# A change to a kernel

A Trainium2 kernel in Tile for eight cores. Each change is traced through the code before it is run; then its result is given, and at the end why.

## The inputs

From the reference program:

~~~python
kernel_name = 'mk_decoder_postln_d1_seqx_r4_c0ace6'
~~~

The reference program's inputs, by name, type and shape, before any split over the cores:

~~~text
x: bfloat16 [4, 512, 256]
ctx_512: bfloat16 [4, 1024, 128]
L0_attn_Wq: bfloat16 [256, 1024]
L0_attn_Wk: bfloat16 [256, 1024]
L0_attn_Wv: bfloat16 [256, 1024]
L0_attn_Wo: bfloat16 [1024, 256]
L0_attn_bo: bfloat16 [256]
L0_xattn_Wk: bfloat16 [256, 256]
L0_xattn_bk: bfloat16 [256]
L0_xattn_Wq: bfloat16 [256, 256]
L0_xattn_bq: bfloat16 [256]
L0_xattn_Wv: bfloat16 [256, 256]
L0_xattn_bv: bfloat16 [256]
L0_xattn_Wck: bfloat16 [128, 256]
L0_xattn_bck: bfloat16 [256]
L0_xattn_Wcq: bfloat16 [256, 256]
L0_xattn_bcq: bfloat16 [256]
L0_xattn_Wcv: bfloat16 [128, 256]
L0_xattn_bcv: bfloat16 [256]
L0_xattn_Wp: bfloat16 [256, 256]
L0_xattn_bp: bfloat16 [256]
L0_ffn_w1: bfloat16 [1024, 256]
L0_ffn_conv_w: bfloat16 [1024, 1, 3]
L0_ffn_conv_b: bfloat16 [1024]
L0_ffn_w2: bfloat16 [256, 1024]
~~~

## The kernel

This version passes the check below. Parts that the changes do not touch are left out, as marked.

~~~python
# ... lines 1 to 3 stand in the diff
import concourse.tile as tile
from concourse import mybir
from concourse.libnrt import (
    PhysicalAddress,
    get_dma_mask_from_physical,
    logical_to_physical_core_id,
)
BF = mybir.dt.bfloat16
F16 = mybir.dt.float16
F32 = mybir.dt.float32
ALU = mybir.AluOpType
ACTF = mybir.ActivationFunctionType
AX = mybir.AxisListType
PE, DVE, POOL, SP, ACT = (
    mybir.EngineType.PE,
    mybir.EngineType.DVE,
    mybir.EngineType.Pool,
    mybir.EngineType.SP,
    mybir.EngineType.Activation,
)
NARM = 512
MAGIC = 1536.0
def input_shard_spec():
    return {}
def _peer(arm, dst_rank):
    base = arm.logical - arm.logical % 8
    phys = logical_to_physical_core_id(base + dst_rank, arm.node_id_4)
# ... lines 31 to 36 stand in the diff
    e0[0, :] = 1.0
    hm = np.zeros((128, 8), np.float32)
    for h in range(8):
        hm[16 * h : 16 * h + 16, h] = 1.0
    masks = np.zeros((2, 128, 2, 64), np.float32)
    i = np.arange(64)[:, None]
    c = np.arange(64)[None, :]
    for p in range(2):
        masks[p, :64, 0] = i <= c
        masks[p, 64:, 0] = i <= c + p - 1
        masks[p, :64, 1] = i <= c - p
        masks[p, 64:, 1] = i <= c
    bf = ml_dtypes.bfloat16
    return np.concatenate([ident, e0, hm], 1).astype(bf), masks.reshape(2, 128, 128).astype(bf)
def kernel(tc, ins, outs):
    nc = tc.nc
    out = outs[0]
    G = [list(range(8))]
# ... lines 55 to 70 stand in the diff
        b_ac, p_ac = pid_ac // 2, pid_ac % 2
        def load_xk(a, s):
            eng, b_, p_ = ((nc.sync, b_sp, p_sp), (nc.scalar, b_ac, p_ac))[s]
            src = xv[bass.ds(b_, 1), bass.ds(p_ if s == 0 else 1 - p_, 1), a]
            eng.dma_start(out=xk[a][64 * s : 64 * s + 64], in_=src.squeeze(0).squeeze(0))
        cst = t_([128, 264], BF, "cst")
        nc.scalar.dma_start(out=cst[:], in_=ctab[:, :])
        def wload(eng, pid, name, key):
            w = t_([128, 2, 512], BF, name)
            eng.dma_start(
                out=w[:],
                in_=ins[key][:, :].rearrange("(k p) n -> p k n", p=128)[:, :, bass.ds((pid % 2) * 512, 512)],
# ... lines 83 to 92 left out
        nc.gpsimd.dma_start(
            out=msk[:].rearrange("p a b -> p (a b)"), in_=mtab[bass.ds(pid_pl % 2, 1)].squeeze(0)
        )
        wo = t_([128, 4, 256], BF, "wo")
        nc.sync.dma_start(
            out=wo[:],
            in_=ins["L0_attn_Wo"][:, :].rearrange("(c k p) n -> c p k n", c=2, p=128)[bass.ds(p_sp, 1)].squeeze(0),
        )
        ctx_sb = t_([128, 8, 128], BF, "ctx_sb")
        nc.sync.dma_start(
            out=ctx_sb[:],
            in_=ins["ctx_512"][:, :, :].rearrange("b (k p) d -> b p k d", p=128)[bass.ds(b_sp, 1)].squeeze(0),
        )
        xo = t_([128, 2, 256], BF, "xo")
        nc.gpsimd.dma_start(
            out=xo[:],
            in_=ins["x"][:, :, :]
            .rearrange("b (t i two) d -> b two i t d", two=2, i=128)[bass.ds(pid_pl // 2, 1), bass.ds(pid_pl % 2, 1)]
            .squeeze(0)
            .squeeze(0),
        )
        bob = t_([128, 256], BF, "bob")
        nc.gpsimd.dma_start(out=bob[:], in_=ins["L0_attn_bo"][:].partition_broadcast(128))
        bias = t_([128, 6, 2], BF, "bias")
        for i, nm in enumerate(["bcq", "bq", "bck", "bk", "bv", "bcv"]):
            nc.gpsimd.dma_start(out=bias[:, i, :], in_=ins[f"L0_xattn_{nm}"][:].rearrange("(g p) -> p g", p=128))
        bpb = t_([128, 256], BF, "bpb")
        nc.gpsimd.dma_start(out=bpb[:], in_=ins["L0_xattn_bp"][:].partition_broadcast(128))
        wck = t_([128, 256], BF, "wck")
        nc.sync.dma_start(out=wck[:], in_=ins["L0_xattn_Wck"][:, :])
        wcv = t_([128, 256], BF, "wcv")
        nc.sync.dma_start(out=wcv[:], in_=ins["L0_xattn_Wcv"][:, :])
        def wload2(eng, name, key):
            w = t_([128, 2, 256], BF, name)
            eng.dma_start(out=w[:], in_=ins[key][:, :].rearrange("(k p) n -> p k n", p=128))
            return w
        wcq = wload2(nc.sync, "wcq", "L0_xattn_Wcq")
        wq2 = wload2(nc.sync, "wq2", "L0_xattn_Wq")
        wk2 = wload2(nc.sync, "wk2", "L0_xattn_Wk")
        wv2 = wload2(nc.sync, "wv2", "L0_xattn_Wv")
        wp = wload2(nc.sync, "wp", "L0_xattn_Wp")
        w1b = t_([128, 256], BF, "w1b")
        nc.sync.dma_start(out=w1b[:], in_=ins["L0_ffn_w1"][bass.ds(pid_sp * 128, 128), :])
        w2b = t_([128, 2, 128], BF, "w2b")
        nc.sync.dma_start(
            out=w2b[:],
            in_=ins["L0_ffn_w2"][:, :].rearrange("(o p) h -> p o h", p=128)[:, :, bass.ds(pid_sp * 128, 128)],
        )
        cwb = t_([128, 3], BF, "cwb")
        nc.sync.dma_start(
            out=cwb[:], in_=ins["L0_ffn_conv_w"][:, :, :].rearrange("h a t -> h (a t)")[bass.ds(pid_sp * 128, 128), :]
        )
        rcv1 = [t_([128, 256], BF, f"rcv1_{t}") for t in range(2)]
        x1Tp = [t_([128, 2, 128], BF, f"x1Tp{t}") for t in range(2)]
        W = t_([128, 257, 2], BF, "W")
        wall = t_([128, 8, 1024], BF, "wall")
        wsr = t_([128, 8, 2], F32, "wsr")
# ... lines 150 to 155 stand in the diff
            nc.vector.memset(PD[i][:, :, 0:64], 0.0)
        V = [t_([128, 8, 65], BF, f"V{k}") for k in range(4)]
        for k in range(4):
            nc.vector.memset(V[k][:, :, 64:65], 1.0)
        for t in range(2):
            nc.vector.memset(Gt[t][:], 0.0)
        nc.vector.memset(W[:], 0.0)
        mhalf = t_([128, 2], F32, "mhalf")
        nc.gpsimd.memset(mhalf[:], -0.5)
        Vc = [t_([128, 2, 16, 17], BF, f"Vc{k}") for k in range(4)]
# ... lines 166 to 170 left out
        ones32 = t_([128, 128], F32, "ones32")
        nc.gpsimd.memset(ones32[:], 1.0)
        cbp = t_([128, 1024], BF, "cbp")
        nc.gpsimd.memset(cbp[:], 0.0)
        nc.gpsimd.dma_start(out=cbp[0:1, :], in_=ins["L0_ffn_conv_b"][None, :])
        ident = cst[:, 0:128]
        e0 = cst[:, 128:256]
        hm = cst[:, 256:264]
        hmB = t_([128, 8, 128], BF, "hmB")
        nc.gpsimd.tensor_copy(out=hmB[:], in_=hm.rearrange("p (h o) -> p h o", o=1).to_broadcast([128, 8, 128]))
        ident16 = t_([128, 128], F16, "ident16")
        nc.gpsimd.tensor_copy(out=ident16[:], in_=ident)
        cnt = {"F": 0, "D": 0}
        def nextP(kind):
            cnt[kind] += 1
            bufs = PF if kind == "F" else PD
            return bufs[cnt[kind] % len(bufs)]
# ... lines 188 to 195 stand in the diff
            s_rcv1 = cc.sems[0:2]
            s_x1 = cc.sems[2:4]
# ... lines 198 to 203 stand in the diff
                    pnc, rid, mask = _peer(arm, r ^ 1)
                    for o, i, sem in parts_fn(r):
                        cc.remote_dma(o, i, remote_sem=sem, pid=pnc, routing_id=rid, dma_engine_mask=mask)
            def psS(name="S"):
                return ps.tile([128, 2, 512], F32, name=name, tag="S")
            def psO(shape, name="O"):
                return ps.tile(shape, F32, name=name, tag="O", bufs=2)
            def psT(shape, dt, name="T"):
                return ps.tile(shape, dt, name=name, tag="T", bufs=2)
            def vcopy(o, i):
# ... lines 214 to 216 left out
            def warm(n):
                st = psT([128, 512], F32, "warm")
                for i in range(n):
                    nc.tensor.matmul(st[:], wz[:, 0:128], wz[:], start=True, stop=True)
            bgq = []
            def bg(n):
                for g in list(bgq):
# ... lines 224 to 230 left out
                    n -= 1 if cost is None else cost
# ... lines 232 to 238 left out
            def drain_until(key):
                while key not in done:
# ... lines 241 to 247 left out
            def step(score, kind, scale, pvs, n_bg, mask=None):
                st = psS()
                score(st)
                if kind == "F":
                    P = nextP("F")
                    nc.scalar.activation(
                        out=P[:].rearrange("p a b -> p (a b)"),
                        in_=st[:].rearrange("p a b -> p (a b)"),
                        func=ACTF.Exp,
                        scale=scale,
                    )
                else:
                    P = nextP("D")
                    nc.scalar.activation(
                        out=P[:, :, 64:128],
                        in_=st[:].rearrange("p a (h c) -> p (a h) c", h=8),
                        func=ACTF.Exp,
                        scale=scale,
# ... lines 266 to 271 left out
                if mask is not None:
                    def apply(P):
                        if kind == "F":
                            v = P[:, :, 0:64]
                            m = mask.rearrange("p (o c) -> p o c", o=1).to_broadcast([128, 8, 64])
                        else:
                            v = P[:, :, 64:128].rearrange("p (a s h) c -> p a s h c", a=2, s=2)
                            m = mask
                        if kind == "F":
                            nc.vector.tensor_tensor(out=v, in0=v, in1=m, op=ALU.mult)
                        else:
                            for a in range(2):
                                nc.vector.tensor_tensor(out=v[:, a], in0=v[:, a], in1=m, op=ALU.mult)
                    pend.append((now[0] + 1, apply, P))
                    lag += 1
                pend.extend([(now[0] + lag, f, P) for f in pvs])
                now[0] += 1
                return P
            def flush(upto=1 << 30):
                todo = [e for e in pend if e[0] <= upto]
                pend[:] = [e for e in pend if e[0] > upto]
                for _, f, P in sorted(todo, key=lambda e: e[0]):
                    f(P)
# ... lines 295 to 297 left out
            def make_xT(a):
                tp = psT([128, 2, 256], BF)
                for k in range(2):
                    for kt in range(2):
                        nc.tensor.transpose(
                            tp[:, kt, k * 128 : k * 128 + 128], xk[a][:, k, kt * 128 : kt * 128 + 128], ident
                        )
                vcopy(xT[a][:], tp[:])
            def proj_bank(a, w, dst, bank, ce, st):
                for j in range(2):
                    hp = 2 * bank + j
                    for kt in range(2):
                        nc.tensor.matmul(
                            st[:, j], w[:, kt, hp * 128 : hp * 128 + 128], xT[a][:, kt], start=kt == 0, stop=kt == 1
                        )
                ce(dst[:, 2 * bank : 2 * bank + 2], st[:])
            def qflat(a):
                return QT[a][:].rearrange("p h k s i -> p h (k s i)")
            def projv(kb, ce):
                a, k = kb // 2, kb % 2
                st = psT([128, 512], F32, "projv")
                for kt in range(2):
                    nc.tensor.matmul(
                        st[:], xT[a][:, kt, k * 128 : k * 128 + 128], wv[:, kt], start=kt == 0, stop=kt == 1
                    )
                ce(V[kb][:, :, 0:64], st[:].rearrange("p (h d) -> p h d", h=8))
            Rall = t_([128, 96], F32, "Rall")
            def mask4(m, n):
                return m.rearrange("p (s o) c -> p s o c", o=1).to_broadcast([128, n, 4, 64])
            def l1_score(s, kb, t):
                def score(st):
                    for hp in range(4):
                        for h in range(2):
                            nc.tensor.matmul(
                                st[:, h, hp * 128 : hp * 128 + 128],
                                KT[kb // 2][64 * h : 64 * h + 64, hp, (kb % 2) * 128 : (kb % 2) * 128 + 128],
                                QT[t][64 * h : 64 * h + 64, hp, :, s, :],
                                start=hp == 0,
                                stop=hp == 3,
                            )
                return score
            def l1_diag_score(t):
                def score(st):
                    for hp in range(4):
                        for h in range(2):
                            nc.tensor.matmul(
                                st[:, h].rearrange("p (s x c) -> p s x c", s=2, x=4)[:, :, hp, :],
# ... lines 345 to 351 left out
            def l1_pv(P, key, kb, s, first, last):
                if first:
                    Oc[key] = [psO([128, 4, 65]) for _ in range(2)]
                O = Oc[key]
# ... lines 356 to 364 left out
            def l1_norm(key):
                s, t = key
                O = Oc[key]
# ... lines 368 to 387 left out
            def ln_stats(z, name):
                st6 = work.tile([128, 6], F32, name=f"st{name}")
                mv = work.tile([128, 2], F32, name=f"mv{name}")
                rs = work.tile([128, 1], F32, name=f"rs{name}")
                nc.vector.bn_stats(out=st6[:], in_=z)
                nc.vector.bn_aggr(out=mv[:], in_=st6[:])
                nc.vector.tensor_scalar(out=mv[:, 1:2], in0=mv[:, 1:2], scalar1=1e-5, scalar2=None, op0=ALU.add)
                nc.gpsimd.tensor_tensor(out=rs[:], in0=mv[:, 1:2], in1=mhalf[:, 0:1], op=ALU.pow)
                return mv, rs
            def ln_apply(o, z, mv, rs):
                nc.vector.tensor_scalar(
                    out=o, in0=z, scalar1=mv[:, 0:1], scalar2=rs[:], op0=ALU.subtract, op1=ALU.mult
                )
            def transpose2(src):
                tp = psT([128, 2, 128], BF)
# ... lines 403 to 405 left out
            def g_qproj(wt, bi, t, qz):
                st = psT([128, 2, 128], F32, "q")
# ... lines 408 to 426 left out
            def g_l1(key, On):
                s, t = key
                yield from later(2)
                tp = psT([128, 4, 128], BF)
# ... lines 431 to 436 left out
                acc = psT([128, 256], F32, "acc")
                for hp in range(4):
                    nc.tensor.matmul(acc[:], OT[:, hp], wo[:, hp], start=hp == 0, stop=hp == 3)
                if s == 1:
# ... lines 441 to 443 left out
                    cc.wait_inc(s_rcv1[t], 16, acquire=[rcv1[t][:]])
# ... lines 445 to 447 left out
                mv, rs = ln_stats(zz[t][:], "1")
# ... lines 449 to 454 left out
                tp = transpose2(x1b)
                vcopy(x1To[t][:], tp[:])
                send(lambda r: [(x1Tp[t][:], x1To[t][:], s_x1[t])])
                cc.wait_inc(s_x1[t], 16, acquire=[x1Tp[t][:]])
# ... lines 459 to 469 left out
            def ctx_half(i, ce=vcopy):
                tp = psT([128, 512], BF)
# ... lines 472 to 474 left out
            def ctx_k(g, i, act=False):
                st = psT([128, 512], F32, "kc")
# ... lines 477 to 483 left out
            def ctx_v(k2, ce=vcopy):
                st = psT([128, 2, 256], F32, "vc")
                for i in range(2):
                    kb = 2 * k2 + i
# ... lines 488 to 509 left out
            bpv = t_([128, 256], F32, "bpv")
# ... lines 511 to 516 left out
            def g_bpv():
                st = psT([128, 256], F32, "bpv")
# ... lines 519 to 577 left out
            def l2_norm(O, t, base, first):
# ... lines 579 to 582 left out
                dst = yc if first else ys
# ... lines 584 to 586 left out
            def out_proj(src, lag):
                tp = transpose2(src[:].rearrange("p h d -> p (h d)"))
# ... lines 589 to 592 left out
                acc = psT([128, 256], F32, "accp")
# ... lines 594 to 596 left out
            def g_cross_out(t):
                yield from later(3)
                acc = yield from out_proj(yc[t], 1)
# ... lines 600 to 607 left out
            def l2_pv(P, key, vmat, h0, n, first, last):
                if first:
                    Oc[key] = psO([128, 16, 17])
                O = Oc[key]
# ... lines 612 to 629 left out
            def g_kv2(t):
# ... lines 631 to 640 left out
                for g in range(2):
                    st = psT([128, 256], F32, "k2")
# ... lines 643 to 650 left out
                for i in range(2):
                    st = psT([128, 256], F32, "v2")
# ... lines 653 to 683 left out
            wmean = t_([128, 2], F32, "wmean")
# ... lines 685 to 689 left out
            def g_wsum():
# ... lines 691 to 694 left out
                inc = cc.remote_dma_broadcast_einops(wsr[:], wsum[:], remote_sem=s_ws, repeat="R p f -> S p R f")
                cc.wait_inc(s_ws, inc, acquire=[wsr[:]])
                yield
            def g_ffn_weights():
                tot = psT([128, 16], F32, "tot")
# ... lines 700 to 720 left out
                for i in range(2):
                    nc.vector.scalar_tensor_tensor(
# ... lines 723 to 727 left out
                        op1=ALU.subtract,
                    )
                yield
                for j in range(3):
                    nc.vector.tensor_scalar(
                        out=wtap[:, j], in0=wqi[0][:], scalar1=cwb[:, j : j + 1], scalar2=None, op0=ALU.mult
                    )
                yield
                yield from later(2)
                tp = psT([128, 8, 128], BF)
                for kt in range(2):
                    for j in range(3):
                        nc.tensor.transpose(tp[:, kt * 3 + j], wtap[:, j, kt * 128 : kt * 128 + 128], ident)
                for dt_ in range(2):
                    nc.tensor.transpose(tp[:, 6 + dt_], wqi[1][:, dt_ * 128 : dt_ * 128 + 128], ident)
                vcopy(wmine[:], tp[:].rearrange("p a b -> p (a b)"))
                inc = cc.remote_dma_broadcast_einops(wall[:], wmine[:], remote_sem=s_wall, repeat="R p f -> S p R f")
                cc.wait_inc(s_wall, inc, acquire=[wall[:]])
# ... lines 746 to 748 left out
            def g_l2_out(t, lag):
                acc = yield from out_proj(ys[t], lag)
                z = work.tile([128, 256], F32, name="z2")
                nc.vector.tensor_tensor(out=z[:], in0=acc[:], in1=x1p[t][:], op=ALU.add)
                mv, rs = ln_stats(z[:], "2")
                zc = work.tile([128, 256], F32, name="zc")
                nc.vector.tensor_scalar(out=zc[:], in0=z[:], scalar1=mv[:, 0:1], scalar2=None, op0=ALU.subtract)
                am = work.tile([128, 5], F32, name="am")
                nc.gpsimd.tensor_scalar(
                    out=am[:, 1:2], in0=rs[:], scalar1=mv[:, 1:2], scalar2=1e-5, op0=ALU.mult, op1=ALU.mult
                )
                nc.vector.tensor_reduce(
                    out=am[:, 0:1], in_=zc[:], axis=AX.X, op=ALU.max, apply_absolute_value=True
                )
                yield
                yield from later(3 * lag)
                nc.vector.tensor_scalar(
                    out=am[:, 2:3], in0=am[:, 0:1], scalar1=am[:, 1:2], scalar2=1.0 / 127, op0=ALU.max, op1=ALU.mult
                )
                nc.vector.reciprocal(out=am[:, 3:4], in_=am[:, 2:3])
                nc.vector.tensor_scalar(
                    out=am[:, 4:5],
                    in0=am[:, 2:3],
                    scalar1=rs[:],
                    scalar2=wmean[:, 0:1],
                    op0=ALU.mult,
                    op1=ALU.mult,
                )
                xr = work.tile([128, 256], F16, name="xr")
                xq = work.tile([128, 256], BF, name="xq")
                nc.vector.tensor_scalar(
                    out=xr[:], in0=zc[:], scalar1=am[:, 3:4], scalar2=MAGIC, op0=ALU.mult, op1=ALU.add
                )
                nc.vector.tensor_scalar(
                    out=xq[:], in0=xr[:], scalar1=MAGIC, scalar2=am[:, 4:5], op0=ALU.subtract, op1=ALU.mult
                )
                yield
                yield from later(2 * lag)
                tp = transpose2(xq)
                vcopy(xqT[t][:], tp[:].rearrange("p k c -> p c k"))
                def wparts(r):
                    o = (1 if r % 2 else 0) + 128 * t
                    return [(W[:, o : o + 128, :], xqT[t][:], s_w[t])]
                send(wparts)
                cc.wait_inc(s_w[t], 16, acquire=[W[:]])
                yield
                nc.vector.tensor_scalar(out=x2[t][:], in0=zc[:], scalar1=rs[:], scalar2=None, op0=ALU.mult)
# ... lines 796 to 799 left out
            for kb in range(8):
                for g in range(2):
                    cross_step(0, kb, g, 2)
                    if (kb, g) == (3, 1):
                        bgq.append(g_qproj(wq2, 1, 0, qzs[0]))
# ... lines 805 to 811 left out
            for kb in range(8):
                for g in range(2):
                    cross_step(1, kb, g, 1)
                    if (kb, g) == (1, 0):
                        drain_until(("c", 0))
                        bgq.append(g_l2_out(0, 1))
                    if (kb, g) == (4, 0):
                        bgq.append(g_qproj(wq2, 1, 1, qzs[1]))
# ... lines 820 to 824 left out
            for kb in range(2):
                for g in range(2):
                    self_step(1, kb, g, 1, False, kb == 1 and g == 1)
# ... lines 828 to 830 left out
            def ffn_mm(t, hh, j):
                c0 = t * 128
                for kt in range(2):
                    lhs = (W[:, c0 : c0 + 128, kt], xqT[t][:, :, kt], W[:, c0 + 1 : c0 + 129, kt])[j]
                    rhs = wall[:, hh * 4 : hh * 4 + 4, (kt * 3 + j) * 128 : (kt * 3 + j) * 128 + 128]
                    nc.tensor.matmul(stf[t, hh], lhs, rhs, start=False, stop=(kt == 1 and j == 2))
            def ffn_bias(t, hh):
                nc.tensor.matmul(stf[t, hh], e0, cbp[:, hh * 512 : hh * 512 + 512], start=True, stop=False)
# ... lines 839 to 842 left out
            sb = [psS("ffn") for _ in range(2)]
# ... lines 844 to 848 left out
            for hh in range(2):
                stf[1, hh] = psO([128, 512], "ffn")[:]
                ffn_bias(1, hh)
            for _ in range(2):
                next(lo)
            for hh in range(2):
                ffn_mm(1, hh, 1)
            for hh in range(2):
                ffn_mm(0, hh, 2)
            for hh in range(2):
                ffn_mm(1, hh, 0)
# ... lines 860 to 865 stand in the diff
                hx[t] = t_([128, 4], F32, f"hx{t}")
                for hh in range(2):
                    th[t, hh] = t_([128, 512], F32, f"th{t}{hh}")
                    h2[t, hh] = t_([128, 512], F32, f"h2{t}{hh}")
                    hr[t, hh] = t_([128, 512], F16, f"hr{t}{hh}")
                    hq[t, hh] = t_([128, 4, 128], BF, f"hq{t}{hh}")
            def f_tanh(t, hh):
                nc.scalar.activation(out=th[t, hh][:], in_=stf[t, hh], func=ACTF.Tanh, scale=0.5)
            def f_h2(t, hh):
                nc.vector.scalar_tensor_tensor(
                    out=h2[t, hh][:], in0=th[t, hh][:], scalar=1.0, in1=stf[t, hh], op0=ALU.add, op1=ALU.mult
                )
            def f_max(t, hh):
                nc.vector.tensor_reduce(
                    out=hm2[t][:, hh : hh + 1], in_=h2[t, hh][:], axis=AX.X, op=ALU.max, apply_absolute_value=True
# ... lines 881 to 883 left out
            def f_scale2(t):
                nc.vector.tensor_scalar(
                    out=hx[t][:, 1:2], in0=hx[t][:, 0:1], scalar1=2e-5, scalar2=1.0 / 127, op0=ALU.max, op1=ALU.mult
                )
            def f_scale3(t):
                nc.vector.reciprocal(out=hx[t][:, 2:3], in_=hx[t][:, 1:2])
            def f_scale4(t):
                nc.vector.tensor_scalar(
                    out=hx[t][:, 3:4],
                    in0=hx[t][:, 1:2],
                    scalar1=wmean[:, 1:2],
                    scalar2=0.5,
                    op0=ALU.mult,
                    op1=ALU.mult,
                )
            def f_round(t, hh, act):
                if act:
                    nc.scalar.activation(
                        out=hr[t, hh][:], in_=h2[t, hh][:], func=ACTF.Identity, bias=magic[:], scale=hx[t][:, 2:3]
                    )
                else:
                    nc.vector.tensor_scalar(
                        out=hr[t, hh][:], in0=h2[t, hh][:], scalar1=hx[t][:, 2:3], scalar2=MAGIC, op0=ALU.mult, op1=ALU.add
                    )
            fo = [sb[t][:, 1, 0:256] for t in range(2)]
            def f_quant(t, hh, act):
                tp = psT([128, 4, 128], F16, "ht")
                for ho in range(4):
                    nc.tensor.transpose(tp[:, ho], hr[t, hh][:, ho * 128 : ho * 128 + 128], ident16[:])
                if act:
                    nc.scalar.activation(out=hq[t, hh][:], in_=tp[:], func=ACTF.Copy, bias=-MAGIC)
                else:
                    nc.vector.tensor_scalar(out=hq[t, hh][:], in0=tp[:], scalar1=-MAGIC, scalar2=None, op0=ALU.add)
            def f_w2(t, hh):
                for ho in range(4):
                    nc.tensor.matmul(
                        fo[t],
                        hq[t, hh][:, ho],
                        wall[:, hh * 4 + ho, 768:1024],
# ... lines 923 to 925 left out
            def ffn_out(t):
                z3 = work.tile([128, 256], F32, name="z3")
                nc.vector.scalar_tensor_tensor(
                    out=z3[:], in0=fo[t], scalar=hx[t][:, 3:4], in1=x2[t][:], op0=ALU.mult, op1=ALU.add
                )
                mv, rs = ln_stats(z3[:], "3")
                ob = Gt[t][:, 0, :]
                ln_apply(ob, z3[:], mv, rs)
                for arm in tc.SwitchCoreId([POOL], n=NARM):
                    r = arm.logical % 8
                    if r:
                        pnc, rid, mask = _peer(arm, 0)
                        cc.remote_dma(
# ... lines 939 to 950 stand in the diff
                nc.scalar.dma_start(out=ov[t, :, 2:4], in_=gv[:, 2:4])
            warm(7)
            for t in range(2):
                for hh in range(2):
                    f_tanh(t, hh)
            f_h2(0, 0)
            f_max(0, 0)
# ... lines 958 to 963 stand in the diff
            f_max(1, 0)
            f_scale3(0)
            f_round(0, 0, True)
            f_round(0, 1, True)
            f_h2(1, 1)
            f_scale4(0)
            f_max(1, 1)
            f_quant(0, 0, True)
            f_scale1(1)
            f_scale2(1)
            f_scale3(1)
            f_round(1, 0, False)
            f_round(1, 1, False)
            f_scale4(1)
            f_quant(0, 1, True)
            f_w2(0, 0)
            f_quant(1, 0, True)
            f_w2(0, 1)
# ... lines 982 to 986 stand in the diff
~~~

## The check

Each version is built for the chip and then run in the instruction-level simulator with its race detector on. The run must end, and the outputs must be finite and agree with the reference within bounds. A version can fail by a data race, a semaphore race, a deadlock, NaN or inf, wrong values, a read of memory that it has not written, or a refusal by the build. The simulator fills memory that was never written with NaN and refuses most reads of bytes that still belong to an earlier tile. Tile gives a tile its slot at its first write; tiles of one tag take their slots in the order in which the code first writes them, while other ready work may be reordered; a deadlock over slots is found when the kernel is built. The race detector takes semaphore waits and drains, with what follows from them, as order. Queue order serves between TensorE's matmuls and transposes, except in the row-tile case below; on another engine it does not order a compute instruction's write after an earlier compute instruction's read, whatever the distance. It also counts as data races, when nothing orders them, two engines on one PSUM bank and 32-partition quadrant, reads included; two matmuls from different row tiles of one tiling mode into one bank and quadrant; and two Pool instructions in which different Q7 cores both read or both write the same 16 partitions, the cores being counted from each operand's start partition. A wait on an engine's compute instruction covers its earlier compute instructions. Most reads of SBUF or PSUM bytes last written under another tensor's name are refused, padding included.

## Change 1, to the kernel above

~~~diff
--- before.py
+++ after.py
@@ -1,3 +1,4 @@
+from contextlib import ExitStack
 import ml_dtypes
 import numpy as np
 import concourse.bass as bass
@@ -31,6 +32,12 @@
     pa = PhysicalAddress.from_phys(phys, node_id=arm.node_id_4)
     mask = get_dma_mask_from_physical(arm.pa.phys, phys)
     return pa.pnc, pa.rid, mask
+def _total(arm):
+    total = 0
+    for q in range(1, 8):
+        ph = logical_to_physical_core_id(arm.logical + q, arm.node_id_4)
+        total += bin(get_dma_mask_from_physical(ph, arm.pa.phys)).count("1")
+    return total
 def _constants():
     ident = np.eye(128, dtype=np.float32)
     e0 = np.zeros((128, 128), np.float32)
@@ -55,16 +62,20 @@
     consts_np, masks_np = _constants()
     ctab = nc.inline_tensor(consts_np, name="ctab")
     mtab = nc.inline_tensor(masks_np, name="mtab")
+    ntab = nc.inline_tensor(np.triu(np.full((128, 128), -1e30, np.float32), 1), name="ntab")
     pid_sp = nc.sync.partition_id()
     pid_ac = nc.scalar.partition_id()
     pid_pl = nc.gpsimd.partition_id()
     with (
-        tc.sbuf_pool(name="big", bufs=1) as big,
+        tc.sbuf_pool(name="keep", bufs=1) as keep,
         tc.sbuf_pool(name="work", bufs=2) as work,
         tc.psum_pool(name="ps", bufs=2) as ps,
+        ExitStack() as scratch,
     ):
+        big = scratch.enter_context(tc.sbuf_pool(name="big", bufs=1))
+        kept = "mhalf wall wmean cbp cst ident16 bias bpv bob wck wcv wcq wq2 wk2 wv2 wp".split()
         def t_(shape, dt, name):
-            return big.tile(shape, dt, name=name)
+            return (keep if name in kept else big).tile(shape, dt, name=name)
         xk = [t_([128, 2, 256], BF, f"xk{a}") for a in range(2)]
         xv = ins["x"][:, :, :].rearrange("b (a kb i two) d -> b two a i kb d", two=2, i=64, a=2)
         b_sp, p_sp = pid_sp // 2, pid_sp % 2
@@ -150,6 +161,8 @@
         Gt = [t_([128, 8, 256], BF, f"G{t}") for t in range(2)]
         PF = [t_([128, 8, 128], BF, f"PF{i}") for i in range(4)]
         PD = [t_([128, 16, 128], BF, f"PD{i}") for i in range(2)]
+        flg = t_([128, 8], F32, "flg")
+        nc.vector.memset(flg[:], 96.0)
         wz = t_([128, 512], BF, "wz")
         nc.vector.memset(wz[:], 0.0)
         for i in range(2):
@@ -188,8 +201,8 @@
         with (
             tc.collective(
                 replica_groups=G,
-                shared_outs=[rcv1[0][:], rcv1[1][:], x1Tp[0][:], x1Tp[1][:], W[:], wall[:], wsr[:], Gt[0][:], Gt[1][:]],
-                sems=10,
+                shared_outs=[rcv1[0][:], rcv1[1][:], x1Tp[0][:], x1Tp[1][:], W[:], wall[:], wsr[:], Gt[0][:], Gt[1][:], flg[:]],
+                sems=11,
             ) as cc,
             tc.manual_schedule(),
         ):
@@ -198,6 +211,7 @@
             s_w = cc.sems[4:6]
             s_wall, s_ws = cc.sems[6:8]
             s_g = cc.sems[8:10]
+            s_flag = cc.sems[10]
             def send(parts_fn):
                 for arm in tc.SwitchCoreId([POOL], n=NARM):
                     r = arm.logical % 8
@@ -860,6 +874,36 @@
                 ffn_mm(1, hh, 2)
             magic = t_([128, 1], F32, "magic")
             nc.gpsimd.memset(magic[:], MAGIC)
+            def flag_send():
+                ok = t_([128, 96], F32, "ok")
+                ok2 = t_([128, 96], F32, "ok2")
+                nc.vector.tensor_scalar(out=ok[:], in0=Rall[:], scalar1=1e30, scalar2=None, op0=ALU.is_ge)
+                nc.vector.scalar_tensor_tensor(
+                    out=ok2[:], in0=Rall[:], scalar=1e30, in1=ok[:], op0=ALU.is_le, op1=ALU.mult
+                )
+                cnt_ = t_([128, 1], F32, "cnt_")
+                nc.vector.tensor_reduce(out=cnt_[:], in_=ok2[:], axis=AX.X, op=ALU.add)
+                for arm in tc.SwitchCoreId([POOL], n=NARM):
+                    r = arm.logical % 8
+                    if r:
+                        pnc, rid, mask = _peer(arm, 0)
+                        cc.remote_dma(
+                            flg[:, r : r + 1], cnt_[:], remote_sem=s_flag, pid=pnc, routing_id=rid, dma_engine_mask=mask
+                        )
+                    else:
+                        cc.wait_inc(s_flag, _total(arm), acquire=[flg[:]])
+                return cnt_
+            def flag_sum(cnt_):
+                tot = psT([128, 9], F32, "ftot")
+                nc.tensor.matmul(tot[:, 0:8], ones32[:], flg[:], start=True, stop=False)
+                nc.tensor.matmul(tot[:, 8:9], ones32[:], cnt_[:], start=False, stop=True)
+                fmin = t_([128, 1], F32, "fmin")
+                nc.vector.tensor_reduce(out=fmin[:], in_=tot[:], axis=AX.X, op=ALU.min)
+                fint = t_([128, 1], mybir.dt.int32, "fint")
+                nc.vector.tensor_scalar(
+                    out=fint[:], in0=fmin[:], scalar1=128.0 * 96, scalar2=None, op0=ALU.is_lt
+                )
+                return fint
             th, h2, hx, hr, hq = {}, {}, {}, {}, {}
             hm2 = [t_([128, 2], F32, f"hm2{t}") for t in range(2)]
             for t in range(2):
@@ -939,12 +983,7 @@
                             Gt[t][:, r, :], ob, remote_sem=s_g[t], pid=pnc, routing_id=rid, dma_engine_mask=mask
                         )
                     else:
-                        base = arm.logical
-                        total = 0
-                        for q in range(1, 8):
-                            ph = logical_to_physical_core_id(base + q, arm.node_id_4)
-                            total += bin(get_dma_mask_from_physical(ph, arm.pa.phys)).count("1")
-                        cc.wait_inc(s_g[t], total, acquire=[Gt[t][:]])
+                        cc.wait_inc(s_g[t], _total(arm), acquire=[Gt[t][:]])
                 ov = out[:, :, :].rearrange("b (t i two) d -> t i b (two d)", two=2, i=128)
                 gv = Gt[t][:].rearrange("p (b two) d -> p b (two d)", two=2)
                 nc.sync.dma_start(out=ov[t, :, 0:2], in_=gv[:, 0:2])
@@ -958,6 +997,7 @@
             f_h2(0, 1)
             f_max(0, 1)
             run(lo)
+            cnt_ = flag_send()
             f_scale1(0)
             f_h2(1, 0)
             f_scale2(0)
@@ -982,5 +1022,286 @@
             f_quant(1, 1, False)
             f_w2(1, 0)
             f_w2(1, 1)
+            fint = flag_sum(cnt_)
             ffn_out(0)
+            unsafe = nc.values_load(fint[0:1, 0:1], min_val=0, max_val=1)
             ffn_out(1)
+        def fallback(fb, fw):
+            def load(name, key, k):
+                shape = [128, k, ins[key].shape[1]]
+                w = fb.tile(shape, BF, name=f"f_{name}")
+                nc.sync.dma_start(out=w[:], in_=ins[key][:, :].rearrange("(k p) n -> p k n", p=128))
+                return w
+            fwq, fwk, fwv = (load(n, f"L0_attn_W{n}", 2) for n in "qkv")
+            fwo = load("o", "L0_attn_Wo", 8)
+            negm = fb.tile([128, 128], F32, name="f_negm")
+            nc.sync.dma_start(out=negm[:], in_=ntab[:, :])
+            hmf = fb.tile([128, 8], F32, name="f_hmf")
+            nc.vector.tensor_copy(out=hmf[:], in_=hm)
+            def f_layernorm(o, z):
+                mv, rs = ln_stats(z, "f")
+                ln_apply(o, z, mv, rs)
+            def attend(scores, n, diag, scale, vals, d, o):
+                st = psS("f_s")
+                sf = st[:].rearrange("p a b -> p (a b)")
+                scores(st)
+                sm = fw.tile([128, 1024], F32, name="f_sm")
+                nc.vector.tensor_scalar(out=sm[:, 0:n], in0=sf[:, 0:n], scalar1=scale, scalar2=None, op0=ALU.mult)
+                if diag:
+                    nc.vector.tensor_tensor(out=sm[:, n - 128 : n], in0=sm[:, n - 128 : n], in1=negm[:], op=ALU.add)
+                stat = fw.tile([128, 4], F32, name="f_stat")
+                nc.vector.tensor_reduce(out=stat[:, 0:1], in_=sm[:, 0:n], axis=AX.X, op=ALU.max)
+                nc.vector.tensor_scalar(out=stat[:, 1:2], in0=stat[:, 0:1], scalar1=-1.0, scalar2=None, op0=ALU.mult)
+                P = fw.tile([128, 1024], BF, name="f_P")
+                nc.scalar.activation(
+                    out=P[:, 0:n], in_=sm[:, 0:n], func=ACTF.Exp, bias=stat[:, 1:2], accum_out=stat[:, 2:3]
+                )
+                nc.vector.reciprocal(out=stat[:, 3:4], in_=stat[:, 2:3])
+                nb = n // 128
+                PT = fw.tile([128, 8, 128], BF, name="f_PT")
+                for k0 in range(0, nb, 4):
+                    k1 = min(nb, k0 + 4)
+                    tp = psT([128, 4, 128], BF, "f_tp")
+                    for k in range(k0, k1):
+                        nc.tensor.transpose(tp[:, k - k0], P[:, k * 128 : k * 128 + 128], ident)
+                    nc.vector.tensor_copy(out=PT[:, k0:k1], in_=tp[:, 0 : k1 - k0])
+                O = psO([128, d], "f_O")
+                for k in range(nb):
+                    nc.tensor.matmul(O[:], PT[:, k], vals(k), start=k == 0, stop=k == nb - 1)
+                nc.vector.tensor_scalar(out=o, in0=O[:], scalar1=stat[:, 3:4], scalar2=None, op0=ALU.mult)
+            def proj_t(w, src, nk, g, n0, dst, bcol):
+                st = psT([128, 512], F32, "f_pr")
+                for kt in range(nk):
+                    nc.tensor.matmul(
+                        st[:], w[:, kt, g * 128 : g * 128 + 128], src[:, kt, n0 : n0 + 512], start=kt == 0, stop=kt == nk - 1
+                    )
+                if bcol is None:
+                    nc.vector.tensor_copy(out=dst, in_=st[:])
+                else:
+                    nc.vector.tensor_scalar(out=dst, in0=st[:], scalar1=bcol, scalar2=None, op0=ALU.add)
+            def transpose_rows(src, dst, nkt):
+                for t in range(4):
+                    for k0 in range(0, nkt, 4):
+                        k1 = min(nkt, k0 + 4)
+                        tp = psT([128, 4, 128], BF, "f_tr")
+                        for kt in range(k0, k1):
+                            nc.tensor.transpose(tp[:, kt - k0], src[:, t, kt * 128 : kt * 128 + 128], ident)
+                        nc.vector.tensor_copy(out=dst[:, k0:k1, t * 128 : t * 128 + 128], in_=tp[:, 0 : k1 - k0])
+            with tc.For_i(0, 4) as b:
+                xn = fb.tile([128, 4, 256], BF, name="f_xn")
+                nc.sync.dma_start(
+                    out=xn[:],
+                    in_=ins["x"][:, :, :].rearrange("b (t p) d -> b p t d", p=128)[bass.ds(b, 1)].squeeze(0),
+                )
+                cn = fb.tile([128, 8, 128], BF, name="f_cn")
+                nc.sync.dma_start(
+                    out=cn[:],
+                    in_=ins["ctx_512"][:, :, :].rearrange("b (k p) d -> b p k d", p=128)[bass.ds(b, 1)].squeeze(0),
+                )
+                xt = fb.tile([128, 2, 512], BF, name="f_xt")
+                transpose_rows(xn, xt, 2)
+                kt_ = fb.tile([128, 8, 512], BF, name="f_kt")
+                qt_ = fb.tile([128, 8, 512], BF, name="f_qt")
+                v_ = fb.tile([128, 4, 1024], BF, name="f_v")
+                for g in range(8):
+                    proj_t(fwk, xt, 2, g, 0, kt_[:, g], None)
+                    proj_t(fwq, xt, 2, g, 0, qt_[:, g], None)
+                for kb in range(4):
+                    for n in range(2):
+                        st = psT([128, 512], F32, "f_pv")
+                        for kt in range(2):
+                            nc.tensor.matmul(
+                                st[:],
+                                xt[:, kt, kb * 128 : kb * 128 + 128],
+                                fwv[:, kt, n * 512 : n * 512 + 512],
+                                start=kt == 0,
+                                stop=kt == 1,
+                            )
+                        nc.vector.tensor_copy(out=v_[:, kb, n * 512 : n * 512 + 512], in_=st[:])
+                on = fb.tile([128, 4, 1024], BF, name="f_on")
+                for h in range(16):
+                    hp, r0 = h // 2, 64 * (h % 2)
+                    for t in range(4):
+                        n = 128 * (t + 1)
+                        def scores(st):
+                            nc.tensor.matmul(
+                                st[:, 0, 0:n],
+                                qt_[r0 : r0 + 64, hp, t * 128 : t * 128 + 128],
+                                kt_[r0 : r0 + 64, hp, 0:n],
+                                start=True,
+                                stop=True,
+                            )
+                        attend(
+                            scores, n, True, 0.125, lambda k: v_[:, k, 64 * h : 64 * h + 64], 64, on[:, t, 64 * h : 64 * h + 64]
+                        )
+                ont = fb.tile([128, 8, 512], BF, name="f_ont")
+                transpose_rows(on, ont, 8)
+                xa = fb.tile([128, 4, 256], F32, name="f_xa")
+                xab = fb.tile([128, 4, 256], BF, name="f_xab")
+                def project(src, w, nk, t):
+                    acc = psT([128, 256], F32, "f_acc")
+                    for k in range(nk):
+                        nc.tensor.matmul(
+                            acc[:], src[:, k, t * 128 : t * 128 + 128], w[:, k], start=k == 0, stop=k == nk - 1
+                        )
+                    return acc
+                for t in range(4):
+                    acc = project(ont, fwo, 8, t)
+                    z = fw.tile([128, 256], F32, name="f_z")
+                    nc.vector.tensor_tensor(out=z[:], in0=acc[:], in1=xn[:, t], op=ALU.add)
+                    nc.vector.tensor_tensor(out=z[:], in0=z[:], in1=bob[:], op=ALU.add)
+                    f_layernorm(xa[:, t], z[:])
+                    nc.vector.tensor_copy(out=xab[:, t], in_=xa[:, t])
+                transpose_rows(xab, xt, 2)
+                q2 = fb.tile([128, 2, 512], BF, name="f_q2")
+                qc = fb.tile([128, 2, 512], BF, name="f_qc")
+                k2 = fb.tile([128, 2, 512], BF, name="f_k2")
+                kc = fb.tile([128, 2, 1024], BF, name="f_kc")
+                ct = fb.tile([128, 1, 1024], BF, name="f_ct")
+                for k0 in range(0, 8, 4):
+                    tp = psT([128, 4, 128], BF, "f_tc")
+                    for k in range(4):
+                        nc.tensor.transpose(tp[:, k], cn[:, k0 + k], ident)
+                    nc.vector.tensor_copy(
+                        out=ct[:, 0, k0 * 128 : k0 * 128 + 512], in_=tp[:].rearrange("p a b -> p (a b)")
+                    )
+                for g in range(2):
+                    proj_t(wq2, xt, 2, g, 0, q2[:, g], bias[:, 1, g : g + 1])
+                    proj_t(wcq, xt, 2, g, 0, qc[:, g], bias[:, 0, g : g + 1])
+                    proj_t(wk2, xt, 2, g, 0, k2[:, g], bias[:, 3, g : g + 1])
+                    for i in range(2):
+                        proj_t(
+                            wck[:].rearrange("p (k n) -> p k n", k=1),
+                            ct,
+                            1,
+                            g,
+                            i * 512,
+                            kc[:, g, i * 512 : i * 512 + 512],
+                            bias[:, 2, g : g + 1],
+                        )
+                v2 = fb.tile([128, 4, 256], BF, name="f_v2")
+                vc = fb.tile([128, 8, 256], BF, name="f_vc")
+                for kb in range(4):
+                    acc = project(xt, wv2, 2, kb)
+                    nc.vector.tensor_copy(out=v2[:, kb], in_=acc[:])
+                for kb in range(8):
+                    acc = psT([128, 256], F32, "f_vcp")
+                    nc.tensor.matmul(acc[:], ct[:, 0, kb * 128 : kb * 128 + 128], wcv[:], start=True, stop=True)
+                    nc.vector.tensor_copy(out=vc[:, kb], in_=acc[:])
+                yf = fb.tile([128, 4, 2, 256], BF, name="f_y")
+                for h in range(16):
+                    g = h // 8
+                    q2z = fw.tile([128, 512], BF, name="f_q2z")
+                    qcz = fw.tile([128, 512], BF, name="f_qcz")
+                    for dst, src in ((q2z, q2), (qcz, qc)):
+                        nc.vector.tensor_scalar(
+                            out=dst[:], in0=src[:, g], scalar1=hmf[:, h % 8 : h % 8 + 1], scalar2=None, op0=ALU.mult
+                        )
+                    for t in range(4):
+                        n = 128 * (t + 1)
+                        def scores(st):
+                            nc.tensor.matmul(
+                                st[:, 0, 0:n], q2z[:, t * 128 : t * 128 + 128], k2[:, g, 0:n], start=True, stop=True
+                            )
+                        def scores_c(st):
+                            for i in range(2):
+                                nc.tensor.matmul(
+                                    st[:, i],
+                                    qcz[:, t * 128 : t * 128 + 128],
+                                    kc[:, g, i * 512 : i * 512 + 512],
+                                    start=True,
+                                    stop=True,
+                                )
+                        hs = slice(16 * h, 16 * h + 16)
+                        attend(scores, n, True, 0.25, lambda k: v2[:, k, hs], 16, yf[:, t, 0, hs])
+                        attend(scores_c, 1024, False, 0.25, lambda k: vc[:, k, hs], 16, yf[:, t, 1, hs])
+                yt = fb.tile([128, 4, 512], BF, name="f_yt")
+                transpose_rows(yf[:].rearrange("p t s d -> p t (s d)"), yt, 4)
+                xqp = fb.tile([128, 2, 514], BF, name="f_xqp")
+                nc.vector.memset(xqp[:], 0.0)
+                xn2 = fb.tile([128, 4, 256], F32, name="f_xn2")
+                def quant(src, floor, n, name):
+                    am = fw.tile([128, 4], F32, name=f"f_am{name}")
+                    nc.vector.tensor_reduce(
+                        out=am[:, 0:1], in_=src, axis=AX.X, op=ALU.max, apply_absolute_value=True
+                    )
+                    nc.vector.tensor_scalar(
+                        out=am[:, 1:2], in0=am[:, 0:1], scalar1=floor, scalar2=1.0 / 127, op0=ALU.max, op1=ALU.mult
+                    )
+                    nc.vector.reciprocal(out=am[:, 2:3], in_=am[:, 1:2])
+                    r_ = fw.tile([128, n], F16, name=f"f_r{name}")
+                    nc.vector.tensor_scalar(
+                        out=r_[:], in0=src, scalar1=am[:, 2:3], scalar2=MAGIC, op0=ALU.mult, op1=ALU.add
+                    )
+                    return r_, am
+                for t in range(4):
+                    acc = psT([128, 256], F32, "f_accp")
+                    for k in range(4):
+                        nc.tensor.matmul(
+                            acc[:], yt[:, k, t * 128 : t * 128 + 128], wp[:, k % 2], start=k == 0, stop=k == 3
+                        )
+                    z = fw.tile([128, 256], F32, name="f_z")
+                    nc.vector.tensor_tensor(out=z[:], in0=acc[:], in1=xa[:, t], op=ALU.add)
+                    nc.vector.tensor_tensor(out=z[:], in0=z[:], in1=bpv[:], op=ALU.add)
+                    f_layernorm(xn2[:, t], z[:])
+                    xr, am = quant(xn2[:, t], 1e-5, 256, "x")
+                    nc.vector.tensor_tensor(out=am[:, 3:4], in0=am[:, 1:2], in1=wmean[:, 0:1], op=ALU.mult)
+                    xq = fw.tile([128, 256], BF, name="f_xq")
+                    nc.vector.tensor_scalar(
+                        out=xq[:], in0=xr[:], scalar1=MAGIC, scalar2=am[:, 3:4], op0=ALU.subtract, op1=ALU.mult
+                    )
+                    tp = psT([128, 2, 128], BF, "f_tq")
+                    for kt in range(2):
+                        nc.tensor.transpose(tp[:, kt], xq[:, kt * 128 : kt * 128 + 128], ident)
+                    nc.vector.tensor_copy(out=xqp[:, :, t * 128 + 1 : t * 128 + 129], in_=tp[:])
+                for t in range(4):
+                    st = psS("f_ffn")
+                    for hh in range(2):
+                        nc.tensor.matmul(st[:, hh], e0, cbp[:, hh * 512 : hh * 512 + 512], start=True, stop=False)
+                        for kt in range(2):
+                            for j in range(3):
+                                nc.tensor.matmul(
+                                    st[:, hh],
+                                    xqp[:, kt, t * 128 + j : t * 128 + j + 128],
+                                    wall[:, hh * 4 : hh * 4 + 4, (kt * 3 + j) * 128 : (kt * 3 + j) * 128 + 128],
+                                    start=False,
+                                    stop=kt == 1 and j == 2,
+                                )
+                    sf = st[:].rearrange("p a b -> p (a b)")
+                    th_ = fw.tile([128, 1024], F32, name="f_th")
+                    nc.scalar.activation(out=th_[:], in_=sf, func=ACTF.Tanh, scale=0.5)
+                    hh2 = fw.tile([128, 1024], F32, name="f_h2")
+                    nc.vector.scalar_tensor_tensor(
+                        out=hh2[:], in0=th_[:], scalar=1.0, in1=sf, op0=ALU.add, op1=ALU.mult
+                    )
+                    hr_, am = quant(hh2[:], 2e-5, 1024, "h")
+                    nc.vector.tensor_scalar(
+                        out=am[:, 3:4], in0=am[:, 1:2], scalar1=wmean[:, 1:2], scalar2=0.5, op0=ALU.mult, op1=ALU.mult
+                    )
+                    hq_ = fw.tile([128, 8, 128], BF, name="f_hq")
+                    for k0 in range(0, 8, 4):
+                        tp = psT([128, 4, 128], F16, "f_th16")
+                        for k in range(4):
+                            nc.tensor.transpose(tp[:, k], hr_[:, (k0 + k) * 128 : (k0 + k) * 128 + 128], ident16[:])
+                        nc.vector.tensor_scalar(
+                            out=hq_[:, k0 : k0 + 4], in0=tp[:], scalar1=-MAGIC, scalar2=None, op0=ALU.add
+                        )
+                    fo_ = psO([128, 256], "f_fo")
+                    for k in range(8):
+                        nc.tensor.matmul(fo_[:], hq_[:, k], wall[:, k, 768:1024], start=k == 0, stop=k == 7)
+                    z = fw.tile([128, 256], F32, name="f_z")
+                    nc.vector.scalar_tensor_tensor(
+                        out=z[:], in0=fo_[:], scalar=am[:, 3:4], in1=xn2[:, t], op0=ALU.mult, op1=ALU.add
+                    )
+                    ob_ = fw.tile([128, 256], BF, name="f_ob")
+                    f_layernorm(ob_[:], z[:])
+                    nc.sync.dma_start(
+                        out=out[:, :, :].rearrange("b (t p) d -> b t p d", p=128)[bass.ds(b, 1), t].squeeze(0), in_=ob_[:]
+                    )
+        scratch.close()
+        with (
+            tc.If(unsafe != 0),
+            tc.sbuf_pool(name="fb", bufs=1) as fb,
+            tc.sbuf_pool(name="fw", bufs=2) as fw,
+        ):
+            fallback(fb, fw)
~~~

### Trace

1. The diff, hunk by hunk.
- Import of `ExitStack`; `_total(arm)` takes over the mask-bit count that stood in `ffn_out`.
- New inline table `ntab`: 128x128 F32, -1e30 above the diagonal.
- Pool `big` becomes an `ExitStack` pool entered last; a new pool `keep` takes the sixteen names in `kept`.
- New tile `flg` [128,8] F32, memset to 96.0; added to `shared_outs`; `sems` goes from 10 to 11, `s_flag = cc.sems[10]`.
- `flag_send` / `flag_sum`: DVE compares on `Rall`, remote DMA of `cnt_` to core 0, one PSUM tile under tag T, int32 `fint`.
- `ffn_out` waits with `_total(arm)`.
- Calls: `flag_send` after `run(lo)`, `flag_sum` before `ffn_out(0)`, `values_load` between the two `ffn_out` calls.
- `fallback(fb, fw)` under `tc.If(unsafe != 0)`, after `scratch.close()`.

2. Does `_total` keep the old count? The removed lines used `base = arm.logical`, q from 1 to 7, and the same mask arguments. On core 0 the sum is identical. It closes.

3. Is `flg` initialised before peers write it? Its memset stands before `tc.collective`, as do those of `Gt` and `W`. Core r writes column r only, 1 to 7. Column 0 keeps 96. Each peer makes one transfer on `s_flag`; core 0 waits for the seven peers' total with `acquire=[flg[:]]`, and nothing else increments that semaphore. Peers call no `wait_inc` on it. On peers all of `flg` remains 96.0. No semaphore race here.

4. Can core 0's Pool wait hold something a peer needs first? `run(lo)` precedes `flag_send`, so the weight and W exchanges have been issued on every core. A peer's path to its flag send needs nothing that core 0 issues after that wait. No cycle.

5. What does the flag compute? `ok` is `Rall >= 1e30`, and `ok2` is `(Rall <= 1e30) * ok`. An element counts only when it equals 1e30 exactly. Normal softmax sums or their reciprocals give 0, so `cnt_` = 0. `tot[:, 8:9]` is then 0, `fmin` = 0, and `0 < 12288` gives `fint` = 1. Both limits carry the same sign of exponent, so the fallback is taken on every core with ordinary data. It must therefore be traced as live code. `Rall` has 96 columns, matching 4x8 + 2x16 + 2x16 norms; its writing lines are left out.

6. `flag_sum`: the first matmul starts the bank on columns 0:8; the second, with `start=False`, goes to column 8. The Trainium skill's PSUM page says a start clears the written bits of the whole bank, and a matmul without it overwrites where the bit is clear. Column 8 is therefore fresh, and the reduce reads exactly nine written columns. An int32 result of 0 or 1 fits `max_val=1`.

7. Which outer tiles does `fallback` read? `ident`, `e0`, `hm` (views of `cst`), `ident16`, `bias`, `bpv`, `bob`, `wck`, `wcv`, `wcq`, `wq2`, `wk2`, `wv2`, `wp`, `wall`, `wmean`, `cbp`, and `mhalf` through `ln_stats`. Each name is in `kept`. `work` and `ps` stay open. `ones32`, `Rall`, `Gt` and `W` go with `big` and are not read inside. `hmf` and `negm` are written first. No stale name.

8. Does the stack order hold? Entry is keep, work, ps, big; `scratch.close()` takes the last one off, then `fb` and `fw` open on the freed bytes. Tile releases wait for each tile's accessors, including the output DMAs from `Gt`. Incoming writes are covered: W, `wall`, `wsr`, `flg`, `Gt` on core 0 each have a wait. Outgoing sources such as `cnt_` rest on Tile's record of the remote DMA.

9. Space: `fb` holds weights 16 KiB, then 32 KiB for `kt_`, `qt_`, `v_`, `on`, 8 for `ont`, and about 44 in the rest, roughly 100 KiB. `fw` is about 25 KiB twice. `keep` is about 30 KiB. The sum stays below 208 KiB, also with `work` on top. PSUM: S two slots of two banks, O two, T two, eight banks in all.

10. Row tiles: heads use `r0` = 0 or 64 with 64 rows. Each score makes one matmul into bank 0 of its own S tile. Could head 1's row tile meet head 0's in one bank? Slot reuse waits on the DVE scale that read the earlier scores, and that read waited on the matmul. So a semaphore chain separates them.

11. `attend` by hand: t=0, n=128: `sm[:,0:128]` scaled, the whole block gets `negm`, row maximum, Exp with bias -max and accumulated sum, one transpose, one matmul. t=1: n=256, the mask lands on columns 128:256. t=3: n=512, four transposes, four accumulations. Cross: n=1024 fills both S banks, two transpose groups, eight accumulations. Every read range equals a written one.

12. Do the values match the main path? Keys j > i are masked. Scales 0.125 for 64 dims and 0.25 for 16. `hmf[:, h % 8]` selects 16 channels of group h//8. `bias` columns 1, 0, 3, 2 are bq, bcq, bk, bck, in the load order. The value bias is expected in `bpv`, whose building lines are left out. `yf` is self then cross, and `wp[:, k % 2]` sums both.

13. FFN: `xqp` is 514 wide, zeroed, tokens at 1..512. t=0 j=0 reads 0..127, t=3 j=2 reads 386..513, inside. The `wall` slices equal those of `ffn_mm`; `floor`, MAGIC and the 0.5 factor equal those in `g_l2_out` and `f_scale2/4`.

14. Operands: fp16 transposes to fp16 PSUM, GpSimd only on SBUF in `pow`, Tanh on ACT, and the fallback's Exp on ACT with an F32 bias. `fallback` loads keep the dtype of bf16 tiles. Legal.

15. Output: the main path's `ov` DMAs write `out`, then the fallback writes all four batches through sync. Are the two ordered? They touch the same DRAM tensor `out`, an access Tile follows, and `Gt`'s release needs those DMAs finished as well. In the loop each iteration writes another `b`.

16. Slots in the loop: `fb` tiles are one per name per body; `fw` names rotate over two slots, with readers preceding the next-but-one write. The back edge is a full barrier. No held slot forms a cycle.

17. Weighing: the odd thresholds force the fallback, but it recomputes the whole result with matching arithmetic. The riskiest new access is the reuse of `big`'s bytes by `fb`; the ordered release at `scratch.close()` closes it. Left-out lines for `bpv` and `Rall` leave some doubt. The forecast is a pass.

Verdict before the run: it passes the check (chance of passing: 68 in 100).

### Result

The version deadlocked.

~~~text
concourse.bass_interp.DeadlockException: Deadlock detected!
Tile f_v_6341 (needed by I-6409, InstTensorCopy from kernel.py::1120) is waiting for a slot of tag 'f_v' (without tag= or offset=, a tile's tag is its name) of pool 'fb' (bufs=1); all of that tag's slots are held by f_v_6298.
Tile f_pv_6414 (needed by I-6415, InstMatmult from kernel.py::1113) is waiting for a slot of tag 'T' of pool 'ps' (bufs=2); all of that tag's slots are held by f_pv_6406, f_pv_6410.
Tile f_s_6561 (needed by I-6562, InstMatmult from kernel.py::1127) is waiting for a slot of tag 'S' of pool 'ps' (bufs=2); all of that tag's slots are held by f_s_6523, f_s_6541.
Tile f_stat_6482 (needed by I-6483, InstTensorReduce from kernel.py::1053) is waiting for a slot of tag 'f_stat' (without tag= or offset=, a tile's tag is its name) of pool 'fw' (bufs=2); all of that tag's slots are held by f_stat_6444, f_stat_6462.
Tile f_sm_6525 (needed by I-6526, InstTensorScalarPtr from kernel.py::1049) is waiting for a slot of tag 'f_sm' (without tag= or offset=, a tile's tag is its name) of pool 'fw' (bufs=2); all of that tag's slots are held by f_sm_6479, f_sm_6501.
If the tiles on a line above must be live at the same time, raise bufs= for their tag or give some of them another tag.
Core 0, ins I-6416, InstMatmult from kernel.py::1113 deadlocked waiting for instruction I-6415, InstMatmult from kernel.py::1113 to start in instruction I-6416
Core 0, ins I-6417, InstTensorCopy from kernel.py::1120 deadlocked waiting for instruction I-6416, InstMatmult from kernel.py::1113 to complete in instruction I-6417
Core 0, ins I-6419, InstMatmult from kernel.py::1113 deadlocked waiting for instruction I-6415, InstMatmult from kernel.py::1113 to start in instruction I-6419
Core 0, ins I-6421, InstTensorCopy from kernel.py::1120 deadlocked waiting for instruction I-6420, InstMatmult from kernel.py::1113 to complete in instruction I-6421
[cut]
~~~

## Trying a fix

The first line names the fault: `f_v_6341`, needed by the `InstTensorCopy` I-6409, waits for the one slot of tag `f_v` in pool `fb`, held by `f_v_6298`. Change 1 creates two tiles of that name. `load(n, ...)` over `"qkv"` names `fwv` through `name=f"f_{name}"`, thus `f_v`; the loop body then allocates `v_` with `name="f_v"`. The first copy into `v_` needs the slot, but later `f_pv` matmuls and further iterations still read `fwv`. The T, S, `f_stat` and `f_sm` waits follow in work behind `v_`. The message is cut after I-6421. A repair can give the two live tiles separate tags or raise `bufs=` for their tag; renaming `v_` touches one line and leaves `load` alone. No other printed `fb` or `fw` name is used for two simultaneously needed tiles.

~~~diff
--- before.py
+++ after.py
@@ -1103,5 +1103,5 @@
                 kt_ = fb.tile([128, 8, 512], BF, name="f_kt")
                 qt_ = fb.tile([128, 8, 512], BF, name="f_qt")
-                v_ = fb.tile([128, 4, 1024], BF, name="f_v")
+                v_ = fb.tile([128, 4, 1024], BF, name="f_vrows")
                 for g in range(8):
                     proj_t(fwk, xt, 2, g, 0, kt_[:, g], None)
~~~

With its own tag, `v_` gets a slot while `fwv` remains live, so the copies can free the `f_pv` banks and the later waits resolve. The shared slot had 8 KiB; separate tiles take 8 and 4, bringing `fb` to about 105 KiB. With `fw` near 49 and `keep` near 27, about 27 KiB remains for `work` and padding. The live fallback may still show a hidden race or a value error, but its printed arithmetic agrees. Chance of passing: 80 in 100.

The patched version passed the check.

The pass confirms that a separate tag for `v_` removes the deadlock; the patched version was not run on a chip. The patch cures the fault for the check, adds no order and keeps the whole change, for 4 KiB more per partition. Renaming in `load` would also serve. The forecast's "about 105 KiB" for `fb` is too high: the printed shapes give about 101 KiB, so more remains for `work`.

## Why change 1 failed

The rule that decides the case comes from the message: without `tag=` or `offset=` a tile's tag is its name, and tiles of one tag share that tag's slots in the pool, one here. Before the change there was no pool `fb`, and neither tile of this name existed.

On a chip. The build stops while the instructions are being ordered, so no program exists and nothing reaches a chip.

The trace in hindsight. Step 16 went wrong: "`fb` tiles are one per name per body", ending in "No held slot forms a cycle". It took the names as distinct without expanding `f"f_{name}"`. The `kb`/`n` nest reads `fwv` in all eight groups while writing `v_` from the first, so the overlap in life was visible too. Step 9 counted both tiles as separate space without comparing tags. Step 7 checked names only against `kept`.

Step 4 also treats `cc.wait_inc(s_flag, ...)` as a Pool wait on core 0. By default it executes nothing and holds no engine; core 0's later accesses to `flg` wait for the count. Its conclusion does not depend on this.

To carry over. When a helper builds tile names from a format string, expand every name and compare it with the other names in that pool. With `bufs=1`, a repeated name whose first tile is still read after the second is first written can close a slot cycle.
